# A change to a kernel

A Trainium2 kernel in raw Bass. Each change is traced through the code before it is run; then its result is given, and at the end why.

## The inputs

From the reference program:

~~~python
kernel_name = 'mk_adaln_attn_ffn_d1_seqx_r8_3fd736'
~~~

The reference program's inputs, by name, type and shape:

~~~text
x: float32 [4, 256, 256]
cond_2048: float32 [4, 256]
L0_cond_W_ih: float32 [256, 768]
L0_cond_W_hh: float32 [256, 768]
L0_cond_b_ih: float32 [768]
L0_cond_b_hh: float32 [768]
L0_attn_Wq: float32 [256, 2048]
L0_attn_bq: float32 [2048]
L0_attn_Wk: float32 [256, 2048]
L0_attn_bk: float32 [2048]
L0_attn_Wv: float32 [256, 2048]
L0_attn_bv: float32 [2048]
L0_attn_Wo: float32 [2048, 256]
L0_attn_bo: float32 [256]
L0_cond2_W_emb: float32 [256, 512]
L0_cond2_b_emb: float32 [512]
L0_cond2_g_norm: float32 [256]
L0_cond2_W_qkv: float32 [256, 768]
L0_cond2_g_q: float32 [16]
L0_cond2_g_k: float32 [16]
L0_cond2_W_out: float32 [256, 256]
L0_ffn_gate_w: float32 [16, 256]
L0_ffn_expert_gate_up: float32 [16, 352, 256]
L0_ffn_expert_down: float32 [16, 256, 176]
L0_ffn_shared_gate_up: float32 [1408, 256]
L0_ffn_shared_down: float32 [256, 704]
L0_ffn_shared_gate_vec: float32 [1, 256]
~~~

## The kernel

This version passes the check below. Parts that the changes do not touch are left out, as marked.

~~~python
from contextlib import ExitStack
import numpy as np
import concourse.bass as bass
from concourse import mybir
P = 128
F32 = mybir.dt.float32
F32R = mybir.dt.float32r
FP16 = mybir.dt.float16
ACT = mybir.ActivationFunctionType
ALU = mybir.AluOpType
AX = mybir.AxisListType
B, T, D = 4, 256, 256
J = D // P
NT = B * T
TILES = NT // P
HALF = 512
H2, DH2 = 16, 16
TC = T // P
E, TOPK, INTER, SHARED = 16, 4, 176, 704
HID = E * INTER + SHARED
NCH = -(-HID // P)
# ... lines 22 to 27 stand in the diff
    def inc(self, instruction, by=1):
        instruction.then_inc(self.sem, by)
        self.n += by
        return self.n
def cut(place, shapes):
    views, start = [], 0
    for shape in shapes:
        n = int(np.prod(shape[1:]))
        view = place[:, start:start + n]
# ... lines 37 to 39 left out
def ahead(nc, stack, tag, shapes, sems, place=None):
    tensors = cut(place, shapes.values()) if place is not None else [
        stack.enter_context(nc.sbuf_tensor(f"{n}_{tag}", s, F32)) for n, s in shapes.items()]
# ... lines 43 to 45 left out
    return held
def gru_block(nc, dram, wq, gruT, QT, load_ahead):
    WS, HS = 32.0, 16.0
    GS = WS * HS
    with ExitStack() as ctx:
        def sb(name, shape, dt=F32):
            return ctx.enter_context(nc.sbuf_tensor(name, shape, dt))
        def sem(name):
# ... lines 54 to 65 stand in the diff
        r_scan = sb("r_scan", [P, 24])
        t_scan = sb("t_scan", [P, 24])
        u_scan = sb("u_scan", [P, 16])
        nv_scan = sb("nv_scan", [P, 16])
        z_sum = sb("z_sum", [P, 8])
        z_gate = sb("z_gate", [P, 8])
        q_bank = [ctx.enter_context(nc.psum_tensor(f"gq{i}", [P, HALF], F32)) for i in range(2)]
        R, Z, N = [[ctx.enter_context(nc.psum_tensor(f"g{g}{i}", [P, HALF], F32))
# ... lines 74 to 84 stand in the diff
            return hq[:, par, q, 1::2]
        def state(par):
# ... lines 87 to 93 stand in the diff
        @block.sync
        def _(sp):
            sp.dma_start(whh[:], dram["whh"]).then_inc(loaded["whh"], 16)
            sp.dma_start(x0[:], dram["x0"]).then_inc(loaded["x0"], 16)
# ... lines 98 to 104 stand in the diff
        @block.tensor
        def _(pe):
            def sums_of(blk, g):
                par, mi = blk % 2, g % 2
                if g < 2:
                    return R[par][:, 0:QB * 8].rearrange("p (t m b) -> p m b t", m=2, b=B)[:, mi]
                if g < 4:
                    return Z[par][:, 0:QB * 16].rearrange("p (t m b q) -> p m q b t", m=2, b=B, q=2)[:, mi, 0]
                return N[par][:, 0:QB * 24].rearrange("p (t m b q) -> p m q b t", m=2, b=B, q=3)[
# ... lines 114 to 131 stand in the diff
            def product(out, w, g, mi, par, qs):
                for j in range(J):
                    rows = slice((g * 2 + mi) * P, (g * 2 + mi + 1) * P)
                    src = hq[:, par, qs, 8 * j + 1:8 * j + 8:2]
                    mm = pe.matmul(out, w[:, j, rows], src, start=False, stop=False,
                                   skip_group_check=True)
                return mm
            for t in range(T):
                blk, k, cur = t // QB, t % QB, t % 2
                bp = blk % 2
# ... lines 142 to 144 left out
                if t == 0:
                    pe.wait_ge(w_one_ready, 1)
                    pe.wait_ge(w_ready, 1)
                pe.wait_ge(h_one, t + 1)
                for mi in range(J):
                    product(r[:, mi], w_two, 0, mi, cur, 0)
                for mi in range(J):
                    product(r[:, mi], w_one, 0, mi, cur, 0)
                for mi in range(J):
                    product(z[:, mi, 0], w_two, 1, mi, cur, 0)
                pe.wait_ge(h_two, t + 1)
                for mi in range(J):
                    mm = product(r[:, mi], w_one, 0, mi, cur, 1)
                mm.then_inc(r_psum, 1)
                for mi in range(J):
                    mm = product(z[:, mi], w_one, 1, mi, cur, slice(0, 2))
                mm.then_inc(z_psum, 1)
                for mi in range(J):
                    product(n[:, mi, 1], w_two, 2, mi, cur, 0)
# ... lines 164 to 194 stand in the diff
                if t == 0:
                    act.wait_ge(cleared, 4)
                act.wait_ge(r_psum, t + 1)
                nc.scalar.activation(r_scan[:, 2::3], R[bp][:, k * 8:(k + 1) * 8], ACT.Sigmoid,
                                     scale=1.0 / GS).then_inc(r_ready, 1)
                act.wait_ge(z_sum_ready, t + 1)
                nc.scalar.activation(z_gate[:], z_sum[:], ACT.Sigmoid,
# ... lines 202 to 224 stand in the diff
            nc.vector.tensor_scalar(state(0), first, HS, None, ALU.mult).then_inc(started, 1)
            dve.wait_ge(h_one, 1)
# ... lines 227 to 243 stand in the diff
                                        AX.X, ALU.add).then_inc(z_sum_ready, 1)
                dve.wait_ge(r_ready, t + 1)
# ... lines 246 to 258 stand in the diff
                                             ALU.mult, ALU.add).then_inc(h_new, 1)
                dve.wait_ge(h_one, t + 2)
                dve.wait_ge(h_new, t + 1)
                nc.vector.tensor_tensor(part(nxt, 1), state(nxt), part(nxt, 0), ALU.subtract) \
# ... lines 263 to 275 stand in the diff
                    state(nxt), 1.0 / HS, 0.0, ALU.mult, ALU.add).then_inc(h_stored, 1)
def attention_buffers(nc, stack):
    return ahead(nc, stack, "attn", {
        "mask": [P, 3 * P], "ident": [P, P], "bo": [1, D], "wkv": [P, 2, 2 * J * P + 1],
        "wo": [P, 2, D + 1]},
        ("const_in", "x_in", "wkv_in0", "wkv_in1", "wo_in0", "wo_in1"))
def attention_loads(sp, dram, a, x1):
    for dst, name in ((a["mask"], "mask"), (a["ident"], "ident"), (a["bo"], "bo")):
        sp.dma_start(dst[:], dram[name]).then_inc(a["const_in"], 16)
    sp.dma_start(a["wkv"][:, 0], dram["wkv"][0]).then_inc(a["wkv_in0"], 16)
    sp.dma_start(a["wo"][:, 0], dram["wo"][0]).then_inc(a["wo_in0"], 16)
    sp.dma_start(a["wkv"][:, 1], dram["wkv"][1]).then_inc(a["wkv_in1"], 16)
    sp.dma_start(x1[:], dram["xr"]).then_inc(a["x_in"], 16)
def attention_block(nc, dram, held, wq, gruT, QT, x1, load_ahead):
    scale = float(DH1) ** -0.5
    units = H1 * B
    with ExitStack() as ctx:
        def sb(name, shape, dt=F32):
            return ctx.enter_context(nc.sbuf_tensor(name, shape, dt))
        def sem(name):
            return ctx.enter_context(nc.semaphore(name))
# ... lines 297 to 326 left out
        q_psum, q_read = sem("q_psum_a"), sem("q_read_a")
        ones_ready, zeros_ready, g_hi_ready, g_lo_ready = (sem(n) for n in (
            "ones_ready", "zeros_ready_a", "g_hi_ready", "g_lo_ready"))
        wk_hi_written, wk_split, wo_hi_written, wo_split = (sem(n) for n in (
            "wk_hi_written", "wk_split", "wo_hi_written", "wo_split"))
        qh_ready, s_psum, k_psum, v_psum, t_psum, o_psum, op_done = (sem(n) for n in (
            "qh_ready", "s_psum", "k_psum", "v_psum", "t_psum", "o_psum", "op_done"))
        k_ready, v_ready, pT_ready, oT_hi_ready, oT_ready = (sem(n) for n in (
# ... lines 335 to 341 stand in the diff
                for hh in range(2):
                    head(i, i * 2 + hh, hh, False)
            head(H1 // 2 - 1, H1 - 2, 0, False)
# ... lines 345 to 351 stand in the diff
                    return
                sp.wait_ge(op_done, 4 * h + 2)
                sp.dma_start(wo[:, 1 - par], dram["wo"][bass.ds(h + 1, 1)]
                             .rearrange("o p n -> (o p) n")).then_inc(wo_in[1 - par], 16)
                if isinstance(h, int) and h + 2 >= H1:
                    return
                sp.wait_ge(k_ready, 4 * h + 4)
                sp.wait_ge(v_psum, 4 * h + 4)
                sp.dma_start(wkv[:, par], dram["wkv"][bass.ds(h + 2, 1)]
# ... lines 361 to 363 left out
        def _(pe):
            def k_unit(par, b, bank):
                for j in range(J):
                    mm = pe.matmul(bank[:, 0:T], wkv[:, par, j * P:(j + 1) * P], gruT[:, j, b, LEADING:],
# ... lines 368 to 378 left out
            def v_unit(par, b, bank):
                for sc in range(TC):
                    for j in range(J):
                        mm = pe.matmul(bank[:, sc * DH1:(sc + 1) * DH1],
                                       gruT[:, j, b, LEADING + sc * P:LEADING + (sc + 1) * P],
# ... lines 384 to 388 left out
                    mm = pe.matmul(bank[:, tc * P:(2 * tc + 1) * P],
                                   qh[:, par, b, tc * P:(tc + 1) * P],
                                   kh[:, par, b, 0:(tc + 1) * P], start=True, stop=True)
                mm.then_inc(s_psum, 1)
            def out_unit(par, b):
                for tc in range(TC):
                    for o, w in ((oT_hi, wo_hi), (oT_hi, wo_lo), (oT_lo, wo_hi)):
                        mm = pe.matmul(acc[b][:, tc * D:(tc + 1) * D], o[:, tc * P:(tc + 1) * P],
# ... lines 397 to 403 stand in the diff
                    mm = pe.matmul(acc[n % B][:, 0:B * QB].rearrange("p (b t) -> p b t", b=B),
                                   wq[:, c, j * P:(j + 1) * P],
                                   gruT[:, j, :, place * QB:(place + 1) * QB],
                                   start=(j == 0), stop=(j == J - 1))
                mm.then_inc(q_psum, 1)
            pe.wait_ge(wkv_in[0], 16)
            for b in range(B):
                if b >= 2:
                    pe.wait_ge(k_ready, b - 1)
                k_unit(0, b, (OB, S[1])[b % 2])
                if b >= 2:
                    pe.wait_ge(v_ready, b - 1)
                v_unit(0, b, (TB, S[0])[b % 2])
                for n in left_after[b]:
                    left_query(n)
            pe.wait_ge(k_ready, B)
# ... lines 420 to 426 stand in the diff
                for tc in range(TC):
                    mm = pe.matmul(acc[b][:, tc * D:(tc + 1) * D], ones[:], bo[:], start=(tc == 0),
                                   stop=False, skip_group_check=True)
            mm.then_inc(op_done, 1)
            pe.wait_ge(g_lo_ready, B)
            pe.wait_ge(zeros_ready, 5)
            def head(i, h, par, last):
                for b in range(B):
# ... lines 435 to 460 left out
                    pe.matmul(OB[:, 0:P], vh[:, par, b, 0:DH1], probsT[:, 0:P],
                              start=True, stop=False, skip_group_check=True)
                    pe.matmul(OB[:, P:T], vh[:, par, b, 0:DH1], probsT[:, P:2 * P],
                              start=False, stop=False, skip_group_check=True)
                    pe.matmul(OB[:, P:T], vh[:, par, b, DH1:2 * DH1], probsT[:, 2 * P:3 * P],
                              start=False, stop=True, skip_group_check=True).then_inc(o_psum, 1)
# ... lines 467 to 472 left out
        def _(act):
            def key(par, b, bank, n):
                act.wait_ge(k_psum, n + 1)
                nc.scalar.activation(kh[:, par, b, :], bank[:, 0:T], ACT.Identity,
                                     bias=wkv[:, par, 2 * J * P:2 * J * P + 1]).then_inc(k_ready, 1)
            def exps(n, par):
                act.wait_ge(nmax_ready, n + 1)
                for tc in range(TC):
                    c = slice(tc * P, (2 * tc + 1) * P)
                    a = nc.scalar.activation(probs[:, par, c], logits[:, par, c], ACT.Exp,
                                             bias=nmax[:, par, tc:tc + 1],
                                             accum_out=rsum[:, par, tc:tc + 1])
                a.then_inc(exp_done, 1)
            for b in range(B):
                nc.scalar.activation(g_hi[:, :, b, :], gruT[:, :, b, LEADING:],
                                     ACT.Copy).then_inc(g_hi_ready, 1)
# ... lines 489 to 495 stand in the diff
                                         ACT.Identity,
                                         bias=wq[:, c, J * P:J * P + 1]).then_inc(q_read, 1)
            exps(0, 0)
            def head(i, h, par, last):
                for b in range(B):
                    u = h * 4 + b
                    if not (last and b == B - 1):
# ... lines 503 to 511 left out
                    nc.scalar.activation(oT_hi[:], OB[:, 0:T], ACT.Identity,
                                         bias=wo[:, par, D:D + 1]).then_inc(oT_hi_ready, 1)
            heads(act, head)
        @block.vector
        def _(dve):
# ... lines 517 to 522 left out
            for b in range(B):
                dve.wait_ge(g_hi_ready, b + 1)
                nc.vector.tensor_tensor(g_lo[:, :, b, :], gruT[:, :, b, LEADING:],
                                        g_hi[:, :, b, :].bitcast(F32),
                                        ALU.subtract).then_inc(g_lo_ready, 1)
# ... lines 528 to 530 left out
            def maxima(n, par, bank):
                dve.wait_ge(s_psum, n + 1)
                nc.vector.memset(waiter[:], 0.0)
                for tc in range(TC):
                    c = slice(tc * P, (2 * tc + 1) * P)
                    a = nc.vector.tensor_tensor_reduce(
                        out=logits[:, par, c], in0=bank[:, c], in1=mask[:, c], scale=scale,
                        scalar=-3.0e38, op0=ALU.add, op1=ALU.max, accum_out=rmax[:, par, tc:tc + 1])
                a.then_inc(max_ready, 1)
                dve.wait_ge(max_ready, n + 1)
                nc.vector.tensor_scalar(nmax[:, par, :], rmax[:, par, :], -1.0, None,
                                        ALU.mult).then_inc(nmax_ready, 1)
# ... lines 543 to 549 left out
            def head(i, h, par, last):
                for b in range(B):
# ... lines 552 to 561 left out
                    nc.vector.scalar_tensor_tensor(out=oT_lo[:], in0=OB[:, 0:T],
                                                   scalar=wo[:, par, D:D + 1],
                                                   in1=oT_hi[:].bitcast(F32), op0=ALU.add,
                                                   op1=ALU.subtract).then_inc(oT_ready, 1)
# ... lines 566 to 570 left out
            for b in range(B):
                nc.vector.tensor_tensor(x1[:, 2 * b:2 * b + 2, :].rearrange("p a d -> p (a d)"),
                                        acc[b][:], x1[:, 2 * b:2 * b + 2, :]
                                        .rearrange("p a d -> p (a d)"), ALU.add) \
                                            .then_inc(x1_ready, 1)
        @block.gpsimd
        def _(pool):
            def query(h, par):
                if isinstance(h, int):
                    src = QT[:, h + 2].rearrange("p b r c -> p b (r c)")
                else:
                    src = QT[:, bass.ds(h + 2, 1)].rearrange("p o b r c -> p (o b) (r c)")
                nc.gpsimd.tensor_copy(qh[:, par], src).then_inc(qh_ready, 1)
            def weights(n, par):
                pool.wait_ge(rinv_ready, n + 1)
                for tc in range(TC):
                    c = slice(tc * P, (2 * tc + 1) * P)
                    a = nc.gpsimd.tensor_tensor(
                        probs[:, par, c], probs[:, par, c],
                        rinv[:, par, tc:tc + 1].to_broadcast([P, (tc + 1) * P]), ALU.mult)
                a.then_inc(p_ready, 1)
            def split(raw, hi, lo, loaded, count, written, n, done):
                pool.wait_ge(loaded, count)
                nc.gpsimd.tensor_tensor(waiter_p[:], raw[0:1, 0:1], raw[0:1, 0:1], ALU.add)
                nc.gpsimd.tensor_copy(hi, raw).then_inc(written, 1)
                pool.wait_ge(written, n)
                nc.gpsimd.tensor_tensor(lo, raw, hi.bitcast(F32), ALU.subtract).then_inc(done, 1)
# ... lines 598 to 621 left out
def adaln_buffers(nc, stack, place):
    return ahead(nc, stack, "adaln", {
        "wemb": [P, J, 2 * D], "bemb": [P, 4], "gnorm": [P, J], "condT": [P, J, B],
        "wqkv": [P, J, 3 * D], "gqk": [P, 2 * D], "wout": [P, J, D], "ident": [P, P],
        "parity": [P, 2]}, ("w_in",), place)
def adaln_loads(sp, dram, a):
    for name in ADALN_LOADS:
        sp.dma_start(a[name][:], dram[name]).then_inc(a["w_in"], 16)
def adaln_block(nc, dram, held, x1, yT, load_ahead):
    eps, scale = 1e-6, float(DH2) ** -0.5
# ... lines 632 to 634 left out
    with ExitStack() as ctx:
        def sb(name, shape, dt=F32):
            return ctx.enter_context(nc.sbuf_tensor(name, shape, dt))
        def sem(name):
            return ctx.enter_context(nc.semaphore(name))
# ... lines 640 to 665 left out
        bk = [ctx.enter_context(nc.psum_tensor(f"cb{i}", [P, HALF], F32)) for i in range(8)]
        w_in = held["w_in"]
        emb_psum, emb_act, gain_ready = (sem(n) for n in ("emb_psum", "emb_act", "gain_ready"))
        ss_ready, rms_ready, rstd_ready, xn_ready = (sem(n) for n in (
            "ss_ready", "rms_ready", "rstd_ready", "xn_ready"))
        xt_psum, xt_done, qk_psum, qk_done, v_psum, v_done = (sem(n) for n in (
            "xt_psum", "xt_done", "qk_psum2", "qk_done", "v_psum2", "v_done"))
        sq_ready, ss2_ready, rms2_ready, rstd2_ready, qn_dve, qn_pool, qn_part = (sem(n) for n in (
            "sq_ready", "ss2_ready", "rms2_ready", "rstd2_ready", "qn_dve", "qn_pool", "qn_part"))
        qn_part_pool = sem("qn_part_pool")
        t_psum, tq_done, tk_done = sem("t_psum2"), sem("tq_done"), sem("tk_done")
        tq_hi, tk_hi = sem("tq_hi"), sem("tk_hi")
        sc_psum, mx_ready, nmx_ready, exp_done = (sem(n) for n in (
            "sc_psum", "mx_ready", "nmx_ready", "exp_done2"))
        tr_psum, pt_dve, pt_act, pv_done = (sem(n) for n in (
            "tr_psum", "pt_dve", "pt_act", "pv_done"))
        v_zero, rinv_ready, norm_done, ot_done, y_psum, y_done = (sem(n) for n in (
# ... lines 683 to 788 left out
        def transposed(eng, n):
# ... lines 790 to 792 left out
            if n % 2:
                nc.scalar.activation(pT[:, n % 4, :], bk[4 + n % 2][:], ACT.Copy) \
# ... lines 795 to 798 left out
        def _(act):
            act.wait_ge(emb_psum, 1)
            for m in range(4):
                nc.scalar.activation(emb[:, m, :], bk[7][:, m * B:(m + 1) * B], ACT.Identity,
                                     bias=bemb[:, m:m + 1]).then_inc(emb_act, 1)
            act.wait_ge(ss_ready, TILES + 1)
            nc.scalar.activation(rms[:], ss[:], ACT.Sqrt, bias=epst[:],
                                 scale=1.0 / D).then_inc(rms_ready, 1)
            act.wait_ge(gain_ready, 2)
            for n in range(B * J):
                b, j = n // J, n % J
                act.wait_ge(xt_psum, n + 1)
                nc.scalar.activation(xnT[:, j, b * T:(b + 1) * T], bk[n % 4][:, 0:T], ACT.Identity,
                                     bias=emb[:, J + j, b:b + 1],
                                     scale=gain[:, j, b:b + 1]).then_inc(xt_done, 1)
            for step in range(TILES + RUN):
                if step >= RUN and (step - RUN) % TC == 0:
                    b = (step - RUN) // TC
                    for j in range(J):
                        act.wait_ge(t_psum, 2 * J * b + j + 1)
                        nc.scalar.activation(qT_hi[:, j, b * T:(b + 1) * T], bk[j][:, 0:T],
                                             ACT.Copy).then_inc(tq_hi, 1)
                    for j in range(J):
                        act.wait_ge(t_psum, 2 * J * b + J + j + 1)
                        for e in range(2):
                            a = nc.scalar.activation(kT_hi[:, j, b, e, :], bk[J + j][:, 0:T],
                                                     ACT.Identity, scale=parity[:, e:e + 1])
                        a.then_inc(tk_hi, 1)
                if step < TILES:
                    act.wait_ge(qk_psum, step + 1)
                    nc.scalar.activation(qk[:, step, :], bk[4 + step % 2][:],
                                         ACT.Copy).then_inc(qk_done, 1)
                if step % TC == 0 and 0 < step <= TILES:
                    rows = slice(step - TC, step)
                    act.wait_ge(ss2_ready, step)
                    nc.scalar.activation(rms2[:, rows, :], ss2[:, rows, :], ACT.Sqrt, bias=epst[:],
                                         scale=1.0 / DH2).then_inc(rms2_ready, 1)
            for n in range(PAIRS + LEAD):
# ... lines 837 to 843 left out
                for e in range(2):
                    h = n % PPT * 2 + e
                    a = nc.scalar.activation(probs[:, n % 4, e, :], bk[n % 4][:, e * T:(e + 1) * T],
                                             ACT.Exp, bias=nmx[:, n % 4, e:e + 1], scale=scale,
# ... lines 848 to 850 left out
        def _(dve):
            nc.vector.memset(epst[:], eps).then_inc(ss_ready, 1)
            for i in range(TILES):
                nc.vector.tensor_tensor_reduce(out=xn[:, i, :], in0=x1[:, i, :], in1=x1[:, i, :],
                                               scale=1.0, scalar=0.0, op0=ALU.mult, op1=ALU.add,
                                               accum_out=ss[:, i:i + 1]).then_inc(ss_ready, 1)
            dve.wait_ge(emb_act, 4)
            nc.vector.tensor_scalar(gain[:].rearrange("p j b -> p (j b)"),
                                    emb[:, 0:J, :].rearrange("p j b -> p (j b)"), 1.0, None,
                                    ALU.add).then_inc(gain_ready, 1)
            dve.wait_ge(gain_ready, 1)
            for j in range(J):
                a = nc.vector.tensor_scalar(gain[:, j, :], gain[:, j, :], gnorm[:, j:j + 1], None,
                                            ALU.mult)
# ... lines 865 to 868 left out
            for i in range(TILES):
                nc.vector.tensor_scalar(xn[:, i, :], x1[:, i, :], rstd[:, i:i + 1], None,
                                        ALU.mult).then_inc(xn_ready, 1)
            dve.wait_ge(v_zero, 1)
            for step in range(TILES + RUN):
                if step >= RUN and (step - RUN) % TC == 0:
                    b = (step - RUN) // TC
                    for j in range(J):
                        cols = slice(b * T, (b + 1) * T)
                        dve.wait_ge(tq_hi, J * b + j + 1)
                        nc.vector.tensor_tensor(qT_lo[:, j, cols], bk[j][:, 0:T],
                                                qT_hi[:, j, cols].bitcast(F32),
                                                ALU.subtract).then_inc(tq_done, 1)
                    for j in range(J):
                        dve.wait_ge(tk_hi, J * b + j + 1)
                        for e in range(2):
                            a = nc.vector.scalar_tensor_tensor(
                                out=kT_lo[:, j, b, e, :], in0=bk[J + j][:, 0:T],
                                scalar=parity[:, e:e + 1], in1=kT_hi[:, j, b, e, :].bitcast(F32),
                                op0=ALU.mult, op1=ALU.subtract)
                        a.then_inc(tk_done, 1)
                i = step
                if step < TILES:
                    dve.wait_ge(v_psum, i + 1)
                    src = bk[6 + i % 2][:, 0:D].rearrange("p (n z d) -> p n z d", z=2, d=DH2)
                    for e in range(2):
                        a = nc.vector.tensor_copy(v[:, i, :, e, e, :], src[:, :, e, :])
# ... lines 896 to 902 left out
                if step < TILES:
                    dve.wait_ge(sq_ready, i + 1)
                    nc.vector.tensor_reduce(ss2[:, i, :],
                                            sq[:, i % 2].rearrange("p (h d) -> p h d", d=DH2),
                                            AX.X, ALU.add).then_inc(ss2_ready, 1)
                if normalised:
# ... lines 909 to 911 left out
                    nc.vector.tensor_tensor(q3, q3, rstd2[:, i, :].unsqueeze(2)
                                            .to_broadcast([P, 32, DH2]),
                                            ALU.mult).then_inc(qn_part, 1)
                    dve.wait_ge(qn_part, b + 1)
                    nc.vector.tensor_tensor(qk[:, i], qk[:, i], gqk[:], ALU.mult) \
                        .then_inc(qn_dve, 1)
            def maxima(n):
# ... lines 919 to 922 left out
                nc.vector.tensor_scalar(nmx[:, n % 4, :], mx[:, n % 4, :], -scale, None,
                                        ALU.mult).then_inc(nmx_ready, 1)
# ... lines 925 to 947 left out
            for n in range(4):
                m, half = n % 2, n // 2
                dve.wait_ge(y_psum, n + 1)
                nc.vector.tensor_tensor(yT[:, m, half * HALF:(half + 1) * HALF], bk[4 + n][:],
                                        oT[:, m, half * HALF:(half + 1) * HALF],
                                        ALU.add).then_inc(y_done, 1)
        @block.gpsimd
        def _(pool):
            nc.gpsimd.memset(v[:], 0.0).then_inc(v_zero, 1)
            for step in range(TILES + 1):
                i = step
                if step < TILES:
# ... lines 960 to 962 left out
                    nc.gpsimd.tensor_tensor(sq[:, i % 2], qk[:, i], qk[:, i],
                                            ALU.mult).then_inc(sq_ready, 1)
                if step % TC == 0 and step > 0:
# ... lines 966 to 968 left out
                    nc.gpsimd.tensor_tensor(q3, q3, rstd2[:, i, :].unsqueeze(2)
                                            .to_broadcast([P, 32, DH2]),
                                            ALU.mult).then_inc(qn_part_pool, 1)
                    pool.wait_ge(qn_part_pool, b + 1)
                    nc.gpsimd.tensor_tensor(qk[:, i], qk[:, i], gqk[:], ALU.mult) \
                        .then_inc(qn_pool, 1)
            for n in range(PAIRS):
                pool.wait_ge(rinv_ready, n + 1)
                heads = slice(n % PPT * 2, n % PPT * 2 + 2)
                nc.gpsimd.tensor_tensor(probs[:, n % 4], probs[:, n % 4],
                                        rinv[:, n // PPT, heads].unsqueeze(2).to_broadcast([P, 2, T]),
                                        ALU.mult).then_inc(norm_done, 1)
# ... lines 981 to 983 left out
def ffn_loads(sp, dram, a):
    sp.dma_start(a["gw"][:], dram["gw"]).then_inc(a["w_in"], 16)
    sp.dma_start(a["ident"][:], dram["ident"]).then_inc(a["w_in"], 16)
    sp.dma_start(a["wf"][:, 0], dram["wf"][0]).then_inc(a["wf_in0"], 16)
    sp.dma_start(a["wf"][:, 1], dram["wf"][1]).then_inc(a["wf_in1"], 16)
def ffn_block(nc, dram, held, x1, yT, out):
# ... lines 990 to 992 left out
    with ExitStack() as ctx:
        def sb(name, shape, dt=F32):
            return ctx.enter_context(nc.sbuf_tensor(name, shape, dt))
        def sem(name):
            return ctx.enter_context(nc.semaphore(name))
# ... lines 998 to 1029 left out
        y_hi_ready, y_lo_ready = sem("y_hi_ready"), sem("y_lo_ready")
        lg_psum, chain, exps, cw_ready, ct_psum, ct_done, es_done = (sem(n) for n in (
            "lg_psum", "chain", "exps", "cw_ready", "ct_psum", "ct_done", "es_done"))
        gu_ready, zeros_ready, d_ready, d_done = (sem(n) for n in (
            "gu_ready", "zeros_ready", "d_ready", "d_done"))
        hi_written, d_hi_written = sem("hi_written"), sem("d_hi_written")
        g_psum, u_psum, c_psum = (sem(n) for n in ("g_psum", "u_psum", "c_psum"))
        g_act, prod_ready, h_made, hi_ready, lo_ready = (sem(n) for n in (
            "g_act", "prod_ready", "h_made", "hi_ready", "lo_ready"))
        out_read = [sem(f"out_read{hf}") for hf in range(2)]
        t_psum, fin_ready, stored = (sem(n) for n in (
# ... lines 1041 to 1044 left out
        def _(sp):
            with sp.Fori(0, NCH // 2 - 1) as i:
                for par in range(2):
                    sp.wait_ge(d_ready, i * 2 + par + 1)
                    sp.dma_start(wf[:, par], dram["wf"][bass.ds(i * 2 + 2 + par, 1)]
# ... lines 1050 to 1057 left out
        def _(pe):
# ... lines 1059 to 1071 left out
            for a in range(4):
                mm = pe.matmul(acc[a][:], w_hi[:, 1, 4 * P:5 * P], h_hi[:, 1, :], start=True,
                               stop=False, skip_group_check=True)
# ... lines 1075 to 1086 left out
            def summed(par, hf):
                for m in range(J):
                    cols = slice((4 + m) * P, (5 + m) * P)
                    for w, h in ((w_hi, h_hi), (w_lo, h_hi), (w_hi, h_lo)):
                        mm = pe.matmul(acc[2 * m + hf][:], w[:, par, cols], h[:, hf, :],
                                       start=False, stop=False, skip_group_check=True)
# ... lines 1093 to 1119 left out
        def _(act):
            for hf in range(2):
                nc.scalar.activation(y_hi[:, :, halves[hf]], yT[:, :, halves[hf]],
                                     ACT.Copy).then_inc(y_hi_ready, 1)
# ... lines 1124 to 1126 left out
            nc.scalar.activation(es[:], lg[:, :, E], ACT.Exp, scale=-1.0).then_inc(es_done, 1)
            with act.Fori(0, NCH // 2) as i:
                for k in range(4):
# ... lines 1130 to 1135 left out
                    nc.scalar.activation(h_hi[:, k % 2, :], hT[:, k % 2, :],
                                         ACT.Copy).then_inc(hi_ready, 1)
            act.wait_ge(d_done, 2 * NCH + 3)
            for m in range(J):
                nc.scalar.activation(outT[:, m, 0:HALF], acc[2 * m][:],
                                     ACT.Copy).then_inc(out_read[0], 1)
        @block.vector
        def _(dve):
# ... lines 1144 to 1174 left out
            nc.vector.tensor_tensor(cw[:, :, 0:E], cw[:, :, 0:E],
                                    rden[:].unsqueeze(2).to_broadcast([P, TILES, E]),
                                    ALU.mult).then_inc(cw_ready, 1)
# ... lines 1178 to 1184 left out
            nc.vector.tensor_tensor(cw_parts[:, :, LO:LO + R17], cw[:], cw_hi[:].bitcast(F32),
                                    ALU.subtract).then_inc(cw_ready, 1)
            for hf in range(2):
                dve.wait_ge(y_hi_ready, hf + 1)
                nc.vector.tensor_tensor(y_lo[:, :, halves[hf]], yT[:, :, halves[hf]],
                                        y_hi[:, :, halves[hf]].bitcast(F32),
                                        ALU.subtract).then_inc(y_lo_ready, 1)
# ... lines 1192 to 1194 left out
            with dve.Fori(0, NCH // 2) as i:
                for k in range(4):
# ... lines 1197 to 1199 left out
                    nc.vector.tensor_tensor(prod[:, k % 2, :], UB[:], act_g[:, k % 2, :],
                                            ALU.mult).then_inc(prod_ready, 1)
                    dve.wait_ge(prod_ready, u + 2)
                    dve.wait_ge(c_psum, u + 1)
                    nc.vector.tensor_tensor(hT[:, k % 2, :], CB[:], prod[:, k % 2, :],
                                            ALU.mult).then_inc(h_made, 1)
                    dve.wait_ge(hi_ready, u + 1)
                    nc.vector.tensor_tensor(h_lo[:, k % 2, :], hT[:, k % 2, :],
                                            h_hi[:, k % 2, :].bitcast(F32),
                                            ALU.subtract).then_inc(lo_ready, 1)
# ... lines 1210 to 1213 left out
            for n in range(4):
                dve.wait_ge(t_psum, n + 1)
                nc.vector.tensor_tensor(fin[:, 2 * n:2 * n + 2, :].rearrange("p i d -> p (i d)"),
                                        (GB, UB, CB, XB)[n][:],
                                        x1[:, 2 * n:2 * n + 2, :].rearrange("p i d -> p (i d)"),
                                        ALU.add).then_inc(fin_ready, 1)
        @block.gpsimd
        def _(pool):
# ... lines 1222 to 1228 left out
            with pool.Fori(0, NCH // 2) as i:
                for par in range(2):
# ... lines 1231 to 1233 left out
                    nc.gpsimd.tensor_tensor(waiter[:], wf[0:1, par, 0:1], wf[0:1, par, 0:1], ALU.add)
                    for cols, written, ready in ((slice(0, 4 * P), hi_written, gu_ready),
# ... lines 1236 to 1241 left out
                        nc.gpsimd.tensor_tensor(w_lo[:, par, cols], wf[:, par, cols],
                                                w_hi[:, par, cols].bitcast(F32),
                                                ALU.subtract).then_inc(ready, 1)
def program(nc, dram, out):
    with ExitStack() as late:
        def sb(stack, name, shape):
            return stack.enter_context(nc.sbuf_tensor(name, shape, F32))
        x1 = sb(late, "x1", [P, TILES, D])
        shared = sb(late, "shared", [P, H1 * (J * P + 1)])
        wq = shared[:].rearrange("p (h n) -> p h n", h=H1)
        adaln = adaln_buffers(nc, late, shared)
        with ExitStack() as early:
            gruT = sb(early, "gruT", [P, J, B, LEADING + T])
            QT = sb(early, "QT", [P, 2 + H1, B, QB, H1])
# ... lines 1256 to 1313 left out
def kernel(**inputs):
# ... lines 1315 to 1318 left out
    dram = {n: nc.dram_tensor(f"in_{n}", a.shape, F32, kind="ExternalInput").ap()
# ... lines 1320 to 1324 left out
~~~

## The check

Each version is built for the chip and then run in the instruction-level simulator with its race detector on. The run must end, and the outputs must be finite and agree with the reference within bounds. A version can fail by a data race, a semaphore race, a deadlock, NaN or inf, wrong values, a read of memory that it has not written, or a refusal by the build. The simulator fills memory that was never written with NaN and refuses most reads of bytes that still belong to an earlier tile.

## Change 1, to the kernel above

~~~diff
--- before.py
+++ after.py
@@ -22,6 +22,7 @@
 H1, DH1 = 16, 128
 QB = T // H1
 LEADING = 2 * QB
+LATE = 2
 class Count:
     def __init__(self, sem):
         self.sem, self.n = sem, 0
@@ -54,12 +55,18 @@
             return ctx.enter_context(nc.semaphore(name))
         x0 = sb("x0", [P, J, B, QB])
         xT = sb("xT", [P, J, B, T])
+        x0_part = sb("x0_part", [P, 2, J, B, QB], FP16)
+        x_part = sb("x_part", [P, 2, J, B, T], FP16)
         wih = sb("wih", [P, J, 3 * D])
+        wih_part = sb("wih_part", [P, 2, J, 3 * D], FP16)
+        wq_part = sb("wq_part", [P, 2, H1, J * P], FP16)
+        g_part = sb("g_part", [P, 2, J, B, QB], FP16)
         whh = sb("whh", [P, J, 3 * D])
         w_one = sb("w_one", [P, J, 3 * D], FP16)
         w_two = sb("w_two", [P, J, 3 * D], FP16)
-        bias = sb("bias_rows", [P, 4 * D])
-        const = sb("const", [P, B * QB])
+        bias_raw = sb("bias_raw", [34, 4 * D])
+        bias = sb("bias_rows", [P, 4 * D], FP16)
+        const = sb("const", [P, B * QB], FP16)
         condT = sb("condT", [P, J, B])
         hq = sb("hq", [P, 2, 2, 16], FP16)
         H = sb("H", [P, 2, 16])
@@ -74,11 +81,14 @@
                     for i in range(2)] for g in "rzn"]
         loaded = {n: sem(f"ld_{n}") for n in ("x0", "xT", "wih", "whh", "bias", "cond", "wq")}
         bias_zero, const_ready, wih_ready = sem("bias_zero"), sem("const_ready"), sem("wih_ready")
-        x_ready, w_one_ready, w_ready = sem("x_ready"), sem("w_one_ready"), sem("w_ready")
+        bias_one, bias_ready = sem("bias_one"), sem("bias_ready")
+        x0_one, x0_ready, x_one, x_ready = sem("x0_one"), sem("x0_ready"), sem("x_one"), sem("x_ready")
+        wih_one, w_one_ready, w_ready = sem("wih_one"), sem("w_one_ready"), sem("w_ready")
+        wq_one, wq_ready, g_one, g_ready = sem("wq_one"), sem("wq_ready"), sem("g_one"), sem("g_ready")
         cleared, started = sem("cleared"), sem("started")
         r_psum, z_psum, n_psum = sem("r_psum"), sem("z_psum"), sem("n_psum")
         r_ready, z_sum_ready, z_ready = sem("r_ready"), sem("z_sum_ready"), sem("z_ready")
-        u_ready, t_ready, n_ready, zh_ready = sem("u_ready"), sem("t_ready"), sem("n_ready"), sem("zh_ready")
+        t_ready, h_in = sem("t_ready"), sem("h_in")
         q_psum, q_read = sem("q_psum"), sem("q_read")
         h_one, h_new, h_two, h_stored = sem("h_one"), sem("h_new"), sem("h_two"), sem("h_stored")
         def part(par, q):
@@ -87,7 +97,7 @@
             return H[:, par, 1::2]
         def query_of(t):
             blk, k = t // QB, t % QB
-            place, c = blk + (k > 0), (k - 1) % H1
+            place, c = blk + (k >= LATE), (k - LATE) % H1
             return (place, c) if place >= 2 else None
         queries = [t for t in range(T) if query_of(t)]
         block = ctx.enter_context(nc.Block())
@@ -98,7 +108,8 @@
             sp.dma_start(wih[:], dram["wih"]).then_inc(loaded["wih"], 16)
             sp.dma_start(condT[:], dram["condT"]).then_inc(loaded["cond"], 16)
             sp.wait_ge(bias_zero, 1)
-            sp.dma_start(bias[0:2, :], dram["gru_bias"]).then_inc(loaded["bias"], 16)
+            for row in (0, 32):
+                sp.dma_start(bias_raw[row:row + 2, :], dram["gru_bias"]).then_inc(loaded["bias"], 16)
             sp.dma_start(xT[:].rearrange("p j b t -> p j (b t)"), dram["xT"]).then_inc(loaded["xT"], 16)
             sp.dma_start(wq, dram["wq"]).then_inc(loaded["wq"], 16)
             load_ahead(sp)
@@ -114,18 +125,20 @@
                     :, mi, 2 if g < 6 else 1]
             def inputs(blk, n):
                 g, k = places[n]
-                src = x0[:] if blk == 0 else xT[:, :, :, blk * QB:(blk + 1) * QB]
                 if k == 0:
                     pe.matmul(sums_of(blk, g), bias[:, g * P:(g + 1) * P],
                               const[:].rearrange("p (b t) -> p b t", b=B), start=(g in (0, 2, 4)),
                               stop=False, skip_group_check=True)
-                else:
-                    pe.matmul(sums_of(blk, g), wih[:, k - 1, g * P:(g + 1) * P], src[:, k - 1],
-                              start=False, stop=False, skip_group_check=True)
-            places = [(g, k) for g in range(8) for k in range(3 if g < 6 else 1)]
-            pe.wait_ge(loaded["bias"], 16)
+                    return
+                j, (w, x) = (k - 1) // 3, ((1, 0), (0, 0), (0, 1))[(k - 1) % 3]
+                src = x0_part[:, x, j] if blk == 0 else \
+                    x_part[:, x, j, :, blk * QB:(blk + 1) * QB]
+                pe.matmul(sums_of(blk, g), wih_part[:, w, j, g * P:(g + 1) * P], src,
+                          start=False, stop=False, skip_group_check=True)
+            places = [(g, k) for g in range(8) for k in range(7 if g < 6 else 1)]
+            pe.wait_ge(bias_ready, 1)
             pe.wait_ge(const_ready, 1)
-            pe.wait_ge(loaded["x0"], 16)
+            pe.wait_ge(x0_ready, 1)
             pe.wait_ge(wih_ready, 1)
             for n in range(len(places)):
                 inputs(0, n)
@@ -164,31 +177,39 @@
                 for mi in range(J):
                     mm = product(n[:, mi, 1::-1], w_one, 2, mi, cur, slice(0, 2))
                 mm.then_inc(n_psum, 1)
-                if t == queries[0]:
-                    pe.wait_ge(loaded["wq"], 16)
                 if query_of(t):
                     place, c = query_of(t)
                     m = queries.index(t)
+                    if t == queries[0]:
+                        pe.wait_ge(wq_ready, H1)
                     if c == 0:
-                        pe.wait_ge(h_stored, t)
+                        pe.wait_ge(g_ready, place - 1)
                     if m >= 2:
                         pe.wait_ge(q_read, m - 1)
                     for j in range(J):
-                        mm = pe.matmul(q_bank[m % 2][:, 0:B * QB].rearrange("p (b t) -> p b t", b=B),
-                                       wq[:, c, j * P:(j + 1) * P],
-                                       gruT[:, j, :, place * QB:(place + 1) * QB],
-                                       start=(j == 0), stop=(j == J - 1))
+                        for w, g in ((1, 0), (0, 0), (0, 1)):
+                            mm = pe.matmul(q_bank[m % 2][:, 0:B * QB].rearrange("p (b t) -> p b t", b=B),
+                                           wq_part[:, w, c, j * P:(j + 1) * P], g_part[:, g, j],
+                                           start=(j == 0 and w == 1), stop=(j == J - 1 and g == 1))
                     mm.then_inc(q_psum, 1)
                 if blk + 1 < T // QB:
                     if t == 0:
-                        pe.wait_ge(loaded["xT"], 16)
+                        pe.wait_ge(x_ready, 1)
                     for i in range(k * len(places) // QB, (k + 1) * len(places) // QB):
                         inputs(blk + 1, i)
+        def flat(ap):
+            return ap.rearrange("p j n -> p (j n)")
         @block.scalar
         def _(act):
+            act.wait_ge(loaded["x0"], 16)
+            nc.scalar.activation(x0_part[:, 0].rearrange("p j b t -> p (j b t)"),
+                                 x0[:].rearrange("p j b t -> p (j b t)"), ACT.Copy,
+                                 scale=HS).then_inc(x0_one, 1)
+            act.wait_ge(loaded["wih"], 16)
+            nc.scalar.activation(flat(wih_part[:, 0]), flat(wih[:]), ACT.Copy,
+                                 scale=WS).then_inc(wih_one, 1)
             act.wait_ge(loaded["whh"], 16)
-            nc.scalar.activation(w_one[:].rearrange("p j n -> p (j n)"),
-                                 whh[:].rearrange("p j n -> p (j n)"), ACT.Copy,
+            nc.scalar.activation(flat(w_one[:]), flat(whh[:]), ACT.Copy,
                                  scale=WS).then_inc(w_one_ready, 1)
             for t in range(T):
                 bp, k = t // QB % 2, t % QB
@@ -202,23 +223,55 @@
                                      scale=1.0 / GS).then_inc(z_ready, 1)
                 act.wait_ge(t_ready, t + 1)
                 nc.scalar.activation(nv_scan[:, 0::2], t_scan[:, 2::3], ACT.Tanh,
-                                     scale=1.0 / GS).then_inc(n_ready, 1)
+                                     scale=1.0 / GS).then_inc(h_in, 1)
                 if query_of(t):
                     place, c = query_of(t)
                     m = queries.index(t)
                     act.wait_ge(q_psum, m + 1)
                     nc.scalar.activation(QT[:, place, :, :, c],
                                          q_bank[m % 2][:, 0:B * QB].rearrange("p (b t) -> p b t", b=B),
-                                         ACT.Identity, bias=wq[:, c, J * P:J * P + 1]) \
-                                             .then_inc(q_read, 1)
+                                         ACT.Identity, bias=wq[:, c, J * P:J * P + 1],
+                                         scale=1.0 / GS).then_inc(q_read, 1)
+                if t == 0:
+                    act.wait_ge(loaded["xT"], 16)
+                if t < B:
+                    nc.scalar.activation(x_part[:, 0, :, t], xT[:, :, t], ACT.Copy,
+                                         scale=HS).then_inc(x_one, 1)
+                if t == B:
+                    act.wait_ge(loaded["wq"], 16)
+                if B <= t < B + H1:
+                    nc.scalar.activation(wq_part[:, 0, t - B], wq[:, t - B, 0:J * P], ACT.Copy,
+                                         scale=WS).then_inc(wq_one, 1)
+                if k == 0 and t > 0:
+                    at = LEADING + t - QB
+                    act.wait_ge(h_stored, t + 1)
+                    if t > 2 * QB:
+                        act.wait_ge(q_psum, queries.index(t) + 1)
+                    nc.scalar.activation(g_part[:, 0].rearrange("p j b t -> p (j b) t"),
+                                         gruT[:, :, :, at:at + QB].rearrange("p j b t -> p (j b) t"),
+                                         ACT.Copy, scale=HS).then_inc(g_one, 1)
         @block.vector
         def _(dve):
-            nc.vector.memset(const[:], GS).then_inc(const_ready, 1)
+            nc.vector.memset(const[:], HS).then_inc(const_ready, 1)
             nc.vector.memset(r_scan[:], 0.0).then_inc(cleared, 1)
             nc.vector.memset(u_scan[:], 0.0).then_inc(cleared, 1)
             nc.vector.memset(hq[:], 0.0).then_inc(cleared, 1)
             dve.wait_ge(cleared, 3)
             nc.vector.memset(r_scan[:, 1::3], 1.0).then_inc(cleared, 1)
+            dve.wait_ge(x0_one, 1)
+            def rest(out, raw, scale, one):
+                return nc.vector.scalar_tensor_tensor(out=out, in0=raw, scalar=scale, in1=one,
+                                                      op0=ALU.mult, op1=ALU.subtract)
+            rest(x0_part[:, 1].rearrange("p j b t -> p (j b t)"),
+                 x0[:].rearrange("p j b t -> p (j b t)"), HS,
+                 x0_part[:, 0].rearrange("p j b t -> p (j b t)")).then_inc(x0_ready, 1)
+            dve.wait_ge(loaded["bias"], 32)
+            dve.wait_ge(bias_zero, 2)
+            for row in (0, 32):
+                nc.vector.tensor_scalar(bias[row:row + 2, :], bias_raw[row:row + 2, :], WS, None,
+                                        ALU.mult).then_inc(bias_one, 1)
+            dve.wait_ge(bias_one, 2)
+            rest(bias[32:34, :], bias_raw[32:34, :], WS, bias[32:34, :]).then_inc(bias_ready, 1)
             dve.wait_ge(loaded["cond"], 16)
             first = condT[:].rearrange("p j b -> p (j b)")
             nc.vector.tensor_scalar(part(0, 0), first, HS, None, ALU.mult).then_inc(h_one, 1)
@@ -227,17 +280,27 @@
             dve.wait_ge(started, 1)
             nc.vector.tensor_tensor(part(0, 1), state(0), part(0, 0), ALU.subtract) \
                 .then_inc(h_two, 1)
-            dve.wait_ge(loaded["wih"], 16)
-            flat = wih[:].rearrange("p j n -> p (j n)")
-            nc.vector.tensor_scalar(flat, flat, GS, None, ALU.mult).then_inc(wih_ready, 1)
+            dve.wait_ge(wih_one, 1)
+            rest(flat(wih_part[:, 1]), flat(wih[:]), WS, flat(wih_part[:, 0])).then_inc(wih_ready, 1)
             dve.wait_ge(w_one_ready, 1)
-            nc.vector.scalar_tensor_tensor(out=w_two[:].rearrange("p j n -> p (j n)"),
-                                           in0=whh[:].rearrange("p j n -> p (j n)"), scalar=WS,
-                                           in1=w_one[:].rearrange("p j n -> p (j n)"),
-                                           op0=ALU.mult, op1=ALU.subtract).then_inc(w_ready, 1)
+            rest(flat(w_two[:]), flat(whh[:]), WS, flat(w_one[:])).then_inc(w_ready, 1)
             for t in range(T):
                 bp, k, cur = t // QB % 2, t % QB, t % 2
                 nxt = 1 - cur
+                if B <= t - 1 < B + H1:
+                    c = t - 1 - B
+                    dve.wait_ge(wq_one, c + 1)
+                    rest(wq_part[:, 1, c], wq[:, c, 0:J * P], WS, wq_part[:, 0, c]).then_inc(wq_ready, 1)
+                if 1 <= t < 1 + B:
+                    dve.wait_ge(x_one, t)
+                    rest(x_part[:, 1, :, t - 1], xT[:, :, t - 1], HS, x_part[:, 0, :, t - 1]) \
+                        .then_inc(x_ready, 1)
+                if k == 1 and t > 1:
+                    at = LEADING + t - 1 - QB
+                    dve.wait_ge(g_one, t // QB)
+                    rest(g_part[:, 1].rearrange("p j b t -> p (j b) t"),
+                         gruT[:, :, :, at:at + QB].rearrange("p j b t -> p (j b) t"), HS,
+                         g_part[:, 0].rearrange("p j b t -> p (j b) t")).then_inc(g_ready, 1)
                 dve.wait_ge(z_psum, t + 1)
                 nc.vector.tensor_reduce(z_sum[:], Z[bp][:, k * 16:(k + 1) * 16]
                                         .rearrange("p (m q) -> p m q", q=2),
@@ -246,13 +309,13 @@
                 dve.wait_ge(n_psum, t + 1)
                 nc.vector.tensor_tensor_scan(t_scan[:], r_scan[:], N[bp][:, k * 24:(k + 1) * 24], 0.0,
                                              ALU.mult, ALU.add).then_inc(t_ready, 1)
+                dve.wait_ge(h_stored, t + 1)
                 dve.wait_ge(z_ready, t + 1)
                 nc.vector.tensor_tensor(nv_scan[:, 1::2], z_gate[:], state(cur),
-                                        ALU.mult).then_inc(zh_ready, 1)
-                dve.wait_ge(h_stored, t + 1)
-                dve.wait_ge(zh_ready, t + 1)
-                dve.wait_ge(u_ready, t + 1)
-                dve.wait_ge(n_ready, t + 1)
+                                        ALU.mult).then_inc(h_in, 1)
+                nc.vector.tensor_scalar(u_scan[:, 1::2], z_gate[:], -HS, HS, ALU.mult,
+                                        ALU.add).then_inc(h_in, 1)
+                dve.wait_ge(h_in, 3 * t + 3)
                 nc.vector.tensor_tensor_scan(hq[:, nxt, 0, :], u_scan[:], nv_scan[:], 0.0,
                                              ALU.mult, ALU.add).then_inc(h_one, 1)
                 nc.vector.tensor_tensor_scan(H[:, nxt, :], u_scan[:], nv_scan[:], 0.0,
@@ -263,13 +326,11 @@
                     .then_inc(h_two, 1)
         @block.gpsimd
         def _(pool):
+            nc.gpsimd.memset(bias_raw[:], 0.0).then_inc(bias_zero, 1)
             nc.gpsimd.memset(bias[:], 0.0).then_inc(bias_zero, 1)
             nc.gpsimd.memset(gruT[:, :, :, 0:LEADING], 0.0).then_inc(h_stored, 1)
             for t in range(T):
                 nxt = 1 - t % 2
-                pool.wait_ge(z_ready, t + 1)
-                nc.gpsimd.tensor_scalar(u_scan[:, 1::2], z_gate[:], -HS, HS, ALU.mult,
-                                        ALU.add).then_inc(u_ready, 1)
                 pool.wait_ge(h_new, t + 1)
                 nc.gpsimd.tensor_scalar(
                     gruT[:, :, :, LEADING + t].rearrange("p j b -> p (j b)"),
@@ -335,7 +396,8 @@
             "k_ready", "v_ready", "pT_ready", "oT_hi_ready", "oT_ready"))
         max_ready, nmax_ready, exp_done, rinv_ready, p_ready, x1_ready = (sem(n) for n in (
             "max_ready", "nmax_ready", "exp_done", "rinv_ready", "p_ready", "x1_ready"))
-        left_after = [range(b * (H1 + 1) // B, (b + 1) * (H1 + 1) // B) for b in range(B)]
+        left = H1 + LATE
+        left_after = [range(b * left // B, (b + 1) * left // B) for b in range(B)]
         block = ctx.enter_context(nc.Block())
         def heads(eng, head):
             with eng.Fori(0, H1 // 2 - 1) as i:
@@ -345,7 +407,7 @@
             head(H1 // 2 - 1, H1 - 1, 1, True)
         @block.sync
         def _(sp):
-            sp.wait_ge(q_read, H1 + 1)
+            sp.wait_ge(q_read, left)
             load_ahead(sp)
             def loads(i, h, par, last):
                 if last:
@@ -397,7 +459,7 @@
                                        w[:, par, :], start=False, stop=False, skip_group_check=True)
                 mm.then_inc(op_done, 1)
             def left_query(n):
-                place, c = H1 + (n > 0), (n - 1) % H1
+                place, c = H1 + (n >= LATE), (n - LATE) % H1
                 if n >= B:
                     pe.wait_ge(q_read, n - B + 1)
                 for j in range(J):
@@ -420,7 +482,7 @@
             pe.wait_ge(v_ready, B)
             pe.wait_ge(qh_ready, 1)
             score_unit(0, 0, S[0])
-            pe.wait_ge(q_read, H1 + 1)
+            pe.wait_ge(q_read, left)
             pe.wait_ge(const_in, 48)
             pe.wait_ge(ones_ready, 1)
             for b in range(B):
@@ -489,7 +551,7 @@
             for b in range(B):
                 key(0, b, (OB, S[1])[b % 2], b)
                 for n in left_after[b]:
-                    place, c = H1 + (n > 0), (n - 1) % H1
+                    place, c = H1 + (n >= LATE), (n - LATE) % H1
                     act.wait_ge(q_psum, n + 1)
                     nc.scalar.activation(QT[:, place, :, :, c],
                                          acc[n % B][:, 0:B * QB].rearrange("p (b t) -> p b t", b=B),
~~~

### Trace

1. Hunks in the diff's order.
 - Constant `LATE = 2`.
 - New FP16 SBUF pairs `x0_part`, `x_part`, `wih_part`, `wq_part`, `g_part`. `bias_raw` [34, 1024] is F32; `bias` and `const` become FP16.
 - New semaphores for each split. `u_ready`, `n_ready`, `zh_ready` fold into `h_in`.
 - `query_of` uses `LATE`.
 - Two bias DMAs land on rows 0 and 32.
 - PE `inputs` grows to 44 places; the query matmul uses FP16 parts.
 - ACT and DVE produce the splits, those of `x_part`, `wq_part` and `g_part` inside the time loop; `u_scan` moves from Pool to DVE.
 - Attention: leftover queries become 18.

2. Space. Additions per partition: `x_part` 8192, `x0_part` 512, `wih_part` 6144, `wq_part` 16384, `g_part` 512, `bias_raw` 4096, less about 2176 from `bias` and `const`: near 33.7 KB. The visible large tensors (`QT` 73728, `shared` 16448, `gruT` 9216, `x1` 8192, the attention buffers about 9.2 KB, the GRU buffers about 65 KB) come to about 182 KB, well under the 208 KiB or so that the Trainium skill's SBUF page calls usable.

3. Bias. Pool clears `bias_raw`, then `bias`. SP waits `bias_zero` 1. Can the second memset meet that wait alone? Each Pool core takes the first memset before the second, and an instruction completes when all cores finish, so 1 means `bias_raw` is clear. DVE waits `loaded["bias"]` 32 (two DMAs of 16) and `bias_zero` 2. Rows 0:2 hold the rounded WS·b; rows 32:34 become the residual after `bias_one` 2. The sum times `const` = HS gives GS·b. Both starts are quadrant starts. This closes.

4. `h_in`. Per step it receives the ACT Tanh and two DVE increments; DVE waits `3 * t + 3`. Can step t+1's Tanh fill in early? It needs `t_ready` t+2, which DVE issues after the wait at t. At t=0 the value 3 needs all three, and at t=255 the value is 768. Exactly met. Moving `u_scan` to DVE puts it in the queue behind the previous step's scans, and DVE has passed `h_new` for that step.

5. Prologue. ACT waits `loaded["x0"]`, `wih`, `whh` in turn; DVE takes `x0_one`, bias, cond, `wih_one`, `w_one_ready`. PE waits `bias_ready`, `const_ready`, `x0_ready`, `wih_ready`. None of these depends on the time loop. `x0_part` and `wih_part` are written whole before PE reads them.

6. `x_part`. Who writes it? ACT: `if t < B: nc.scalar.activation(x_part[:, 0, :, t], xT[:, :, t], ...)`. The shape is [P, 2, J, B, T], so index t selects batch t: batch 0 at step 0, batch 1 at step 1, batch 3 at step 3. DVE writes the residual of batch t−1 at steps 1 to 4, each one `x_ready`.
 PE reads it in `inputs(blk + 1, i)` with `x_part[:, x, j, :, blk * QB:(blk + 1) * QB]`, all four batches. The only gate is `if t == 0: pe.wait_ge(x_ready, 1)`.
 Does the first trip reach a read? At k=0 the range is 0 to 44//16 = 2, so i = 0 and 1. `places[0]` is (0, 0), the bias. `places[1]` is (0, 1): j=0, w=1, x=0, hence `x_part[:, 0, 0, :, 16:32]`, batches 0 to 3.
 At that point `x_ready` 1 covers batch 0 alone. Batch 1 is written by ACT at its step 1, behind `r_psum` 2 and step 1's Tanh, which need PE's step 1 matmuls; these are issued after this read. Batches 1, 2, 3 are therefore unwritten on every schedule.

7. The same access afterwards. At t=1 the range is 2 to 88//16 = 5, again all batches. ACT's write of batch 1 waits on `t_ready` 2, which follows `n_psum` 2, and PE issues those reads after that increment. Nothing orders that write against the reads, so a race follows in the next step.

8. `wq_part`. ACT writes c = t−4 at steps 4 to 19. DVE writes the residual c = t−5 at the start of steps 5 to 20, one `wq_ready` each; the sixteenth comes at step 20. PE has `if t == queries[0]: pe.wait_ge(wq_ready, H1)`. `query_of(18)`: blk 1, k 2, place 2, c 0; t=17 gives place 1. So `queries[0]` = 18 and PE waits for 16 there.
 How far can DVE go with PE stopped inside step 18? It finishes step 18 (`n_psum` 19 is issued before the wait) and at the start of step 19 brings `wq_ready` to 15. Then `dve.wait_ge(z_psum, 20)` needs PE's step 19. PE stands at 16, DVE at `z_psum` 20: a cycle, also certain, but at step 18.

9. `g_part`. At t=16 ACT waits `h_stored` 17 (the memset plus steps 0 to 15) and copies columns 32 to 47; DVE at t=17 makes `g_ready` 1; PE at t=18 waits place−1 = 1. At t=48 ACT waits `q_psum` for the query at t=48, which is c = 14 of the old place; the last, c = 15, is at t=49. PE's query at t=49 reads `g_part` while ACT may already overwrite it at t=48: index(48)+1 covers only t=48. That is a possible further race, after the cycle of step 8.

10. Leftovers. Queries in the loop number 256−18 = 238, and 16·16−238 = 18 = `left`; `left_query` gives place 16 for n = 0, 1 with c = 14, 15, then place 17 with c = 0 to 15. Consistent.

11. Forecast. Three faults stand: the read of unwritten `x_part` batches at the end of PE step 0, the unordered write from step 1, and the `wq_ready` cycle at step 18. The first is certain and met first. The memory is NaN-filled, so it could also be named as NaN on the way; the event itself is a read of bytes never written.

Verdict before the run: it reads memory that it has not written, or goes out of bounds (chance of passing: 2 in 100).

### Result

The version read memory that it had not written, or went out of bounds.

~~~text
RuntimeError: Attempt to read data for sbuf tensor x_part (id: 18) accessed memory that's partially uninitialized
~~~

## Trying a fix

Step 6 names this fault: `x_part` is the partially uninitialized tensor, read across all four batches behind `x_ready` 1. All batches must be split before step 0's gate opens, with `x_ready` counted to `B`. Steps 8 and 9's `wq_ready` cycle and `g_part` overwrite are mended too.

~~~diff
--- before.py
+++ after.py
@@ -181,6 +181,6 @@
                     place, c = query_of(t)
                     m = queries.index(t)
-                    if t == queries[0]:
-                        pe.wait_ge(wq_ready, H1)
+                    if place == 2:
+                        pe.wait_ge(wq_ready, c + 1)
                     if c == 0:
                         pe.wait_ge(g_ready, place - 1)
@@ -195,5 +195,5 @@
                 if blk + 1 < T // QB:
                     if t == 0:
-                        pe.wait_ge(x_ready, 1)
+                        pe.wait_ge(x_ready, B)
                     for i in range(k * len(places) // QB, (k + 1) * len(places) // QB):
                         inputs(blk + 1, i)
@@ -235,7 +235,7 @@
                 if t == 0:
                     act.wait_ge(loaded["xT"], 16)
-                if t < B:
-                    nc.scalar.activation(x_part[:, 0, :, t], xT[:, :, t], ACT.Copy,
-                                         scale=HS).then_inc(x_one, 1)
+                    for b in range(B):
+                        nc.scalar.activation(x_part[:, 0, :, b], xT[:, :, b], ACT.Copy,
+                                             scale=HS).then_inc(x_one, 1)
                 if t == B:
                     act.wait_ge(loaded["wq"], 16)
@@ -243,7 +243,7 @@
                     nc.scalar.activation(wq_part[:, 0, t - B], wq[:, t - B, 0:J * P], ACT.Copy,
                                          scale=WS).then_inc(wq_one, 1)
-                if k == 0 and t > 0:
-                    at = LEADING + t - QB
-                    act.wait_ge(h_stored, t + 1)
+                if k == LATE - 1 and t > LATE - 1:
+                    at = LEADING + t - (LATE - 1) - QB
+                    act.wait_ge(h_stored, t)
                     if t > 2 * QB:
                         act.wait_ge(q_psum, queries.index(t) + 1)
@@ -292,10 +292,11 @@
                     dve.wait_ge(wq_one, c + 1)
                     rest(wq_part[:, 1, c], wq[:, c, 0:J * P], WS, wq_part[:, 0, c]).then_inc(wq_ready, 1)
-                if 1 <= t < 1 + B:
-                    dve.wait_ge(x_one, t)
-                    rest(x_part[:, 1, :, t - 1], xT[:, :, t - 1], HS, x_part[:, 0, :, t - 1]) \
-                        .then_inc(x_ready, 1)
-                if k == 1 and t > 1:
-                    at = LEADING + t - 1 - QB
+                if t == 1:
+                    for b in range(B):
+                        dve.wait_ge(x_one, b + 1)
+                        rest(x_part[:, 1, :, b], xT[:, :, b], HS, x_part[:, 0, :, b]) \
+                            .then_inc(x_ready, 1)
+                if k == LATE and t > LATE:
+                    at = LEADING + t - LATE - QB
                     dve.wait_ge(g_one, t // QB)
                     rest(g_part[:, 1].rearrange("p j b t -> p (j b) t"),
~~~

ACT splits four batches in step 0 and DVE finishes them before its `z_psum` 2 wait, so PE can wait for `x_ready` 4 without a cycle. Query c needs only `wq_ready` c + 1. `g_part` is replaced after the k = 1 query, c = 15, and is ready at k = 2. No tensor grows. The first failure hid later code: left-out waits in the attention or an accuracy bound could still fail, but the printed counts close. Chance of passing: 82 in 100.

The patched version passed the check.

The run bears out the cause and shows that the three mends pass together; none was run alone, and the patched version was not run on a chip. The patch cures the read. It gives up the spread of the x splits over ACT's steps 0 to 3 and DVE's steps 1 to 4: PE's step 0 now waits for all four. "All batches must be split before step 0's gate opens" is too strong, since a later first read would also do.

## Why change 1 failed

The rule, from the message and the code: every byte that a plain matmul reads must have been written before, and a count proves only the writes that gave it and those ordered before them. Before change 1, PE read `xT`, which one DMA filled whole before `pe.wait_ge(loaded["xT"], 16)` passed.

A chip would be harmed: by the code, stale SBUF bytes would enter the gate sums of block 1.

The trace in hindsight. The forecast was right, by the right cause; step 6 decided it.

Step 8 is false where DVE "at the start of step 19 brings `wq_ready` to 15" and stands at "`z_psum` 20". ACT at t = 18 first waits `q_psum` 1, which the stalled PE query owes, so it never writes c = 14. `wq_one` stops at 14, `wq_ready` at 14, and DVE stops at `wq_one` 15. The cycle itself holds by the code, not run; the patched version waits `c + 1` instead.

Step 9's race on `g_part` also follows from the printed lines, not run, but it comes a block sooner than t = 49: ACT's copy at t = 32 has waited only for the query with c = 14, and PE's query at t = 33, c = 15, still reads the old place. The patched version moves the copy to `k == LATE - 1`, after `q_psum` for c = 15. The first result settles neither of these two.

To carry over. When one whole-tensor load is replaced by slices produced inside a loop, compare the slices that the consumer's first read spans with the count it waits for, and check that the producer of the last slice does not itself wait on that consumer.
